# A change to a kernel

A Trainium2 kernel in raw Bass. Each change is traced through the code before it is run; then its result is given, and at the end why.

## The inputs

The reference program's inputs, by name, type and shape:

~~~text
r_dense_features: float32 [512, 128]
ids: int32 [512, 26]
tbl_0: float32 [1000, 128]
tbl_1: float32 [1000, 128]
tbl_2: float32 [125000, 128]
tbl_3: float32 [1000, 128]
tbl_4: float32 [12500, 128]
tbl_5: float32 [12500, 128]
tbl_6: float32 [1000, 128]
tbl_7: float32 [1250, 128]
tbl_8: float32 [1000, 128]
tbl_9: float32 [12500, 128]
tbl_10: float32 [12500, 128]
tbl_11: float32 [1000, 128]
tbl_12: float32 [1000, 128]
tbl_13: float32 [1250, 128]
tbl_14: float32 [1000, 128]
tbl_15: float32 [1000, 128]
tbl_16: float32 [1000, 128]
tbl_17: float32 [12500, 128]
tbl_18: float32 [1000, 128]
tbl_19: float32 [12500, 128]
tbl_20: float32 [1000, 128]
tbl_21: float32 [1250, 128]
tbl_22: float32 [1250, 128]
tbl_23: float32 [1250, 128]
tbl_24: float32 [12500, 128]
tbl_25: float32 [1250, 128]
W_top1: float32 [607, 512]
b_top1: float32 [512]
W_top2: float32 [512, 256]
b_top2: float32 [256]
W_top3: float32 [256, 1]
~~~

## The kernel

This version passes the check below. Lines that stand in the diff are not repeated here, as marked.

~~~python
from contextlib import ExitStack
import numpy as np
import concourse.bass as bass
from concourse import mybir
P = 128
QUAD = 32
# ... lines 7 to 20 stand in the diff
RCHUNKS = 8
PADDED = P * RCHUNKS
RAW_BUFS = 3
# ... lines 24 to 54 stand in the diff
    with ExitStack() as ctx:
        def sb(name, shape, dt=fp32):
            return ctx.enter_context(nc.sbuf_tensor(name, shape, dt))
        def pb(name, cols):
            return ctx.enter_context(nc.psum_tensor(name, [P, cols], fp32))
        def sem(name):
            return ctx.enter_context(nc.semaphore(name))
        ids_sb = sb("ids_sb", [P, TILES * SPARSE], i32)
        oh_ids_rows = sb("oh_ids_rows", [ONEHOTS, BATCH], i32)
        oh_ids_r = sb("oh_ids_r", [ONEHOTS, BATCH], fp32r)
        row_pick = sb("row_pick", [ONEHOTS, ONEHOTS, P], fp32r)
        rowno_i = sb("rowno_i", [P, RCHUNKS], i32)
        rowno = sb("rowno", [P, RCHUNKS])
        minus_rowno = sb("minus_rowno", [P, RCHUNKS])
        id_off = sb("id_off", [P, RCHUNKS - DVE_CHUNKS, BATCH])
        table_sb = sb("table_sb", [P, RAW_BUFS, RCHUNKS * DIM])
        table_hi = sb("table_hi", [P, SPLIT_BUFS, RCHUNKS * DIM], fp32r)
# ... lines 72 to 82 stand in the diff
        b1_sb = sb("b1_sb", [P, N1])
        b2_sb = sb("b2_sb", [P, N2])
        h1 = sb("h1", [P, N1, P])
        h2 = sb("h2", [P, N2, P])
        y_sb = sb("y_sb", [1, BATCH])
        ident = sb("ident", [P, P])
        fill_ps = [pb(f"fill_ps{i}", BANK) for i in range(2)]
        gram_ps = [pb(f"gram_ps{i}", 2 * BANK) for i in range(2)]
        h1_ps = pb("h1_ps", BANK)
        h2_ps = pb("h2_ps", BANK)
        ids_in = sem("ids_in")
        dense_in = sem("dense_in")
        table_in = [sem(f"table_in{k}") for k in range(ONEHOTS)]
        oh_rows_in = sem("oh_rows_in")
        oh_rows_ready = sem("oh_rows_ready")
        row_pick_ready = sem("row_pick_ready")
        rowno_int = sem("rowno_int")
        minus_ready = sem("minus_ready")
        rowno_ready = sem("rowno_ready")
        hi_ready = sem("hi_ready")
        lo_ready = sem("lo_ready")
        ids_for_dve = sem("ids_for_dve")
        ids_for_act = sem("ids_for_act")
        onehot_dve = sem("onehot_dve")
        onehot_act = sem("onehot_act")
# ... lines 108 to 113 stand in the diff
        small_in = sem("small_in")
# ... lines 115 to 121 stand in the diff
        fill_read = [sem(f"fill_read{i}") for i in range(2)]
        gram_ready = sem("gram_ready")
# ... lines 124 to 129 stand in the diff
        h2_ready = sem("h2_ready")
        y_psum = sem("y_psum")
        y_ready = sem("y_ready")
        out_done = sem("out_done")
        block = ctx.enter_context(nc.Block())
        def fill_no(t, g):
            return 1 + t * len(GROUPS) + g
        def dve_reads(t, g):
            return fill_no(t, g) % 2 == 0
        def fills_of_bank(bank, upto):
            return (upto - bank + 1) // 2
        def transposed(n):
            return n // 2 + 1
        def lookup_ps(k):
# ... lines 144 to 174 stand in the diff
            def load_table(k):
                if k >= RAW_BUFS:
                    sp.wait_ge(hi_ready, k - RAW_BUFS + 1)
                    sp.wait_ge(lo_ready, k - RAW_BUFS + 1)
                rows = tables[ONEHOT_TABLES[k]].rearrange("(p c) d -> p (c d)", c=RCHUNKS)
                sp.dma_start(table_sb[:, k % RAW_BUFS, :], rows).then_inc(table_in[k], 16)
            sp.dma_start(ids_sb[:, :], ids).then_inc(ids_in, 16)
            load_table(0)
            load_table(1)
            sp.dma_start(dense_sb[:, :, :], dense.rearrange("(t p) d -> p t d", p=P)).then_inc(dense_in, 16)
            for k in range(2, 7):
                load_table(k)
            sp.dma_start(w_dense_sb[:, :, :], w_dense).then_inc(w_dense_in, 16)
            sp.dma_start(w3_sb[:, :], w3).then_inc(small_in, 16)
            sp.dma_start(b1_sb[:, :], b1).then_inc(small_in, 16)
            sp.dma_start(b2_sb[:, :], b2).then_inc(small_in, 16)
            for k in range(7, ONEHOTS):
                load_table(k)
            sp.dma_start(w_inter_sb[:, :, :], w_inter).then_inc(w_inter_in, 16)
            sp.dma_start(w2_sb[:, :, :], w2.rearrange("(k p) n -> p k n", p=P)).then_inc(w2_in, 16)
            sp.wait_ge(y_ready, TILES)
            sp.dma_start(out.rearrange("b a -> a b"), y_sb[:, :]).then_inc(out_done, 16)
            sp.wait_ge(out_done, 16)
        @block.gpsimd
        def _(pool):
            pool.memset(ident[:, :], 0.0).then_inc(ident_zero, 1)
            pool.iota(rowno_i[:, :], pattern=[[1, RCHUNKS]], base=0, channel_multiplier=RCHUNKS) \
                .then_inc(rowno_int, 1)
            pool.wait_ge(ident_zero, 1)
            pool.affine_select(out=ident[:, :], in_=ident[:, :], compare_op=ALU.not_equal, fill=1.0,
                               base=0, pattern=[[-1, P]], channel_multiplier=1).then_inc(ident_ready, 1)
            pool.wait_ge(ids_in, 16)
            for t in range(TILES):
                if t >= ROW_BUFS:
                    for bank in range(2):
                        pool.wait_ge(filled[bank], fills_of_bank(bank, fill_no(t - ROW_BUFS, len(GROUPS) - 1) + 1))
                for g, group in enumerate(GROUPS):
                    for pos in group:
# ... lines 213 to 219 stand in the diff
        def _(act):
# ... lines 221 to 227 stand in the diff
                if not dve_reads(t, g):
# ... lines 229 to 242 stand in the diff
            def hidden2(t):
                act.wait_ge(h2_psum, t + 1)
                for n in range(N2):
                    nc.scalar.activation(h2[:, n, :], h2_ps[:, n * P:(n + 1) * P], ACT.Relu,
                                         bias=b2_sb[:, n:n + 1]).then_inc(h2_ready, 1)
            def high_parts(k):
                act.wait_ge(table_in[k], 16)
                if k >= SPLIT_BUFS:
                    act.wait_ge(onehot_used, RCHUNKS * (k - SPLIT_BUFS + 1))
                nc.scalar.activation(table_hi[:, k % SPLIT_BUFS, :], table_sb[:, k % RAW_BUFS, :], ACT.Copy).then_inc(hi_ready, 1)
            act.wait_ge(rowno_int, 1)
            nc.scalar.activation(minus_rowno[:, :], rowno_i[:, :], ACT.Copy, scale=-1.0).then_inc(minus_ready, 1)
            act.wait_ge(oh_rows_in, 16)
            nc.scalar.activation(oh_ids_r[:, :], oh_ids_rows[:, :], ACT.Copy).then_inc(oh_rows_ready, 1)
            high_parts(0)
            act.wait_ge(minus_ready, 1)
            for k in range(ONEHOTS):
                act.wait_ge(ids_for_act, k + 1)
                if k >= 1:
                    act.wait_ge(onehot_act, (RCHUNKS - DVE_CHUNKS) * k)
                for c in range(DVE_CHUNKS, RCHUNKS):
                    nc.scalar.activation(id_off[:, c - DVE_CHUNKS, :], h2_ps[:, :], ACT.Abs,
                                         bias=minus_rowno[:, c:c + 1]).then_inc(id_off_ready, 1)
                if k >= 2:
                    act.wait_ge(onehot_used, RCHUNKS * (k - 1))
                act.wait_ge(id_off_ready, (RCHUNKS - DVE_CHUNKS) * (k + 1))
                nc.scalar.activation(onehot[:, k % 2, DVE_CHUNKS:, :], id_off[:, :, :], ACT.Relu, bias=1.0, scale=-1.0) \
                    .then_inc(onehot_act, RCHUNKS - DVE_CHUNKS)
                if k + 1 < ONEHOTS:
                    high_parts(k + 1)
# ... lines 273 to 296 stand in the diff
        def _(dve):
            def fill_to_featT(t, g):
                n = fill_no(t, g)
# ... lines 300 to 310 stand in the diff
                    nc.vector.tensor_scalar(h1[:, n, :], layer1_ps(t, n), b1_sb[:, n:n + 1], 0.0,
                                            ALU.add, ALU.max).then_inc(h1_ready, 1)
            def scores(t):
# ... lines 314 to 320 stand in the diff
                .then_inc(row_pick_ready, 1)
            dve.wait_ge(rowno_int, 1)
            nc.vector.tensor_copy(rowno[:, :], rowno_i[:, :]).then_inc(rowno_ready, 1)
            dve.wait_ge(rowno_ready, 1)
            for k in range(ONEHOTS):
# ... lines 326 to 337 stand in the diff
                if k >= 1:
                    for t, g in AFTER_LOOKUP[k - 1]:
# ... lines 340 to 361 stand in the diff
        def _(pe):
            def lookup(k):
                if k >= 4:
                    pe.wait_ge(lookup_read, k // 2 * 2 - 2)
                pe.wait_ge(lo_ready, k + 1)
                pe.wait_ge(hi_ready, k + 1)
                for c in range(RCHUNKS):
                    rows = slice(c * DIM, (c + 1) * DIM)
                    if c < DVE_CHUNKS:
                        pe.wait_ge(onehot_dve, DVE_CHUNKS * k + c + 1)
                    else:
                        pe.wait_ge(onehot_act, (RCHUNKS - DVE_CHUNKS) * (k + 1))
                    nc.tensor.matmul(lookup_ps(k), table_hi[:, k % SPLIT_BUFS, rows], onehot[:, k % 2, c, :],
                                     start=(c == 0), stop=False)
                    last = nc.tensor.matmul(lookup_ps(k), table_lo[:, k % SPLIT_BUFS, rows], onehot[:, k % 2, c, :],
                                            start=False, stop=(c == RCHUNKS - 1))
                    last.then_inc(onehot_used, 1)
            def spread_ids(k):
                if k == 0:
                    pe.wait_ge(row_pick_ready, 1)
                    pe.wait_ge(oh_rows_ready, 1)
                else:
                    pe.wait_ge(onehot_dve, DVE_CHUNKS * k)
                nc.tensor.matmul(h1_ps[:, :], row_pick[:, k, :], oh_ids_r[:, :], start=True, stop=True) \
                    .then_inc(ids_for_dve, 1)
                if k > 0:
                    pe.wait_ge(id_off_ready, (RCHUNKS - DVE_CHUNKS) * k)
                nc.tensor.matmul(h2_ps[:, :], row_pick[:, k, :], oh_ids_r[:, :], start=True, stop=True) \
                    .then_inc(ids_for_act, 1)
            def fill(t, g):
                n = fill_no(t, g)
                pe.wait_ge(rows_in[t][g], 16 * len(GROUPS[g]))
                if n >= 2:
# ... lines 395 to 453 stand in the diff
                if t > 0:
                    pe.wait_ge(y_ready, t)
                for half in range(2):
                    if half == 0 or t < LAST:
                        pe.wait_ge(h1_ready, N1 * t + (half + 1) * N1 // 2)
                    else:
                        pe.wait_ge(h1_act, N1 // 2)
                    for n in range(N2):
                        for k in range(half * N1 // 2, (half + 1) * N1 // 2):
                            last = nc.tensor.matmul(h2_ps[:, n * P:(n + 1) * P], w2_sb[:, k, n * P:(n + 1) * P],
                                                    h1[:, k, :], start=(n == 0 and k == 0), stop=(k == N1 - 1),
                                                    skip_group_check=True)
                last.then_inc(h2_psum, 1)
            def layer3(t):
                if t == 0:
                    pe.wait_ge(small_in, 48)
                pe.wait_ge(h2_ready, N2 * (t + 1))
                for k in range(N2):
                    last = nc.tensor.matmul(h2_ps[0:1, N2 * P:(N2 + 1) * P], w3_sb[:, k:k + 1], h2[:, k, :],
                                            start=(k == 0), stop=(k == N2 - 1))
                last.then_inc(y_psum, 1)
            spread_ids(0)
            for k in range(ONEHOTS):
                if k + 1 < ONEHOTS:
                    spread_ids(k + 1)
                lookup(k)
                if k == 0:
                    pe.wait_ge(ident_ready, 1)
                    pe.wait_ge(dense_in, 16)
                    for t in range(TILES):
                        last = nc.tensor.transpose(fill_ps[0][:, t * P:(t + 1) * P], dense_sb[:, t, :], ident[:, :])
# ... lines 485 to 521 stand in the diff
    import concourse.bacc as _bacc
    from concourse import mybir as _mybir
    from concourse.bass_utils import run_bass_kernel_spmd as _run
    arr = {k: _np.ascontiguousarray(v) for k, v in inputs.items()}
    w1 = arr["W_top1"]
    data = {
        "dense": arr["r_dense_features"],
        "ids": _np.ascontiguousarray(arr["ids"].reshape(TILES, P, SPARSE).transpose(1, 0, 2).reshape(P, -1)),
        **{f"tbl_{n}": arr[f"tbl_{n}"] for n in range(SPARSE) if n not in ONEHOT_TABLES},
        **{f"tbl_{n}": _np.concatenate([arr[f"tbl_{n}"], _np.zeros((PADDED - ROWS, DIM), arr[f"tbl_{n}"].dtype)])
           for n in ONEHOT_TABLES},
        "oh_ids": _np.ascontiguousarray(arr["ids"][:, list(ONEHOT_TABLES)].T),
        "w_inter": first_layer_layout(w1),
        "w_dense": _np.ascontiguousarray(_np.stack([w1[:DIM], w1[-DIM:]], axis=1)),
        "b1": _np.ascontiguousarray(arr["b_top1"].reshape(N1, P).T),
        "w2": arr["W_top2"],
        "b2": _np.ascontiguousarray(arr["b_top2"].reshape(N2, P).T),
        "w3": _np.ascontiguousarray(arr["W_top3"].reshape(N2, P).T),
    }
    nc = _bacc.Bacc("TRN2", target_bir_lowering=False, num_devices=1)
    ap = {k: nc.dram_tensor(k, v.shape, _mybir.dt.from_np(v.dtype), kind="ExternalInput").ap()
          for k, v in data.items()}
    out = nc.dram_tensor("scores", (BATCH, 1), _mybir.dt.float32, kind="ExternalOutput").ap()
    tower(nc, ap["dense"], ap["ids"], ap["oh_ids"], [ap[f"tbl_{n}"] for n in range(SPARSE)], ap["w_inter"], ap["w_dense"],
          ap["b1"], ap["w2"], ap["b2"], ap["w3"], out)
    r = _run(nc, [data], core_ids=[0])
    return r.results[0]["scores"]
~~~

## The check

Each version is built for the chip and then run in the instruction-level simulator with its race detector on. The run must end, and the outputs must be finite and agree with the reference within bounds. A version can fail by a data race, a semaphore race, a deadlock, NaN or inf, wrong values, a read of memory that it has not written, or a refusal by the build. The simulator fills memory that was never written with NaN and refuses most reads of bytes that still belong to an earlier tile.

## Change 1, to the kernel above

~~~diff
--- before.py
+++ after.py
@@ -7,14 +7,10 @@
 BATCH, DIM, SPARSE = 512, 128, 26
 FEATS = SPARSE + 1
 TILES = BATCH // P
-SLOTS = P // 4
 HID1, HID2 = 512, 256
 N1, N2 = HID1 // P, HID2 // P
-COLS = FEATS - 1
-CHUNKS = -(-COLS // 4)
 BANK = 512
-SLOTS_PER_BANK = 16
-GROUP = 4
+LAST = TILES - 1
 ONEHOT_TABLES = (0, 1, 3, 6, 8, 11, 12, 14, 15, 16)
 ONEHOTS = len(ONEHOT_TABLES)
 ROWS = 1000
@@ -24,31 +20,27 @@
 ROW_BUFS = 3
 SPLIT_BUFS = 3
 DVE_CHUNKS = 6
-DVE_STEP = 3
-FIELD_AT = [0] + [1 + n for n in ONEHOT_TABLES] + [1 + n for n in range(SPARSE) if n not in ONEHOT_TABLES]
-GATHERED = list(range(1 + ONEHOTS, FEATS))
-GROUPS = [[g for g in range(4 * c + 1, 4 * c + 5) if g in GATHERED] for c in range(CHUNKS)]
-GROUPS = [group for group in GROUPS if group]
-LAST = TILES - 1
-LAST_CUT = 5
-STAGES = [(t, 0, CHUNKS) for t in range(LAST)] + [(LAST, 0, LAST_CUT), (LAST, LAST_CUT, CHUNKS)]
-BESIDE = (3, 0, 0, 2)
-AFTER_LOOKUP = [[(0, 0), (0, 1)], [(0, 2)], [(0, 3), (0, 4)], [(1, 0)], [(1, 1)], [(1, 2)], [(1, 3), (1, 4)],
-                [(2, 0)], [(2, 1)], [(2, 2)]]
-EARLY = [fill for fills in AFTER_LOOKUP for fill in fills]
-L1_AFTER, L3_AFTER = 0, 2
-def last_position(c1):
-    return min(4 * c1, COLS)
-def copies(stage):
-    _, c0, c1 = STAGES[stage]
-    return 2 * min(4, last_position(c1) - 4 * c0)
-def copies_done(stage):
-    return sum(copies(u) for u in range(stage + 1))
-def groups_of_stage(stage):
-    t, c0, c1 = STAGES[stage]
-    return [g for g, group in enumerate(GROUPS) if 4 * c0 < group[-1] <= last_position(c1)]
-def chunk_rows(c):
-    return QUAD * (min(4, COLS - 4 * c) - 1) + FEATS - 1
+SLOTS = 32
+DENSE_SLOT = 2
+PAIR_SLOTS = ((4, 7), (9, 10), (0, 1), (3, 5), (6, 8))
+COPIED = (2, 4, 7, 9, 10)
+FIRST_GATHERED = 1 + ONEHOTS
+GROUP = 4
+GROUPS = [range(p, p + GROUP) for p in range(FIRST_GATHERED, FEATS, GROUP)]
+FIELD_AT = {DENSE_SLOT: 0}
+FIELD_AT.update(zip([slot for pair in PAIR_SLOTS for slot in pair], [1 + n for n in ONEHOT_TABLES]))
+FIELD_AT.update(zip(range(FIRST_GATHERED, FEATS), [1 + n for n in range(SPARSE) if n not in ONEHOT_TABLES]))
+ZCHUNKS = 4
+CUT = (3, 9, 16, 22)
+ABOVE = ((0, 6, 7, 13), (3, 5, 8, 10), (11, 12, 15, 16), (14, 17, 18, 21))
+BELOW = ((13, 19, 20, 26), (22, 23, 24, 25), (0, 1, 3, 4), (5, 6, 8, 9))
+ZCOPIES = 2 * len(CUT)
+AFTER_LOOKUP = [[(0, 0)], [(0, 1)], [(0, 2)], [(0, 3)], [], [(1, 0)], [(1, 1)], [(1, 2)], [(1, 3)], [(2, 0)]]
+def quads(cols):
+    a, b, c, d = cols
+    if a + d == b + c:
+        return a, c - a, b - a
+    raise ValueError(cols)
 def tower(nc, dense, ids, oh_ids, tables, w_inter, w_dense, b1, w2, b2, w3, out):
     fp32, fp32r, i32 = mybir.dt.float32, mybir.dt.float32r, mybir.dt.int32
     ALU, ACT = mybir.AluOpType, mybir.ActivationFunctionType
@@ -72,11 +64,11 @@
         table_lo = sb("table_lo", [P, SPLIT_BUFS, RCHUNKS * DIM], fp32r)
         onehot = sb("onehot", [P, 2, RCHUNKS, BATCH], fp32r)
         dense_sb = sb("dense_sb", [P, TILES, DIM])
-        gathered = sb("gathered", [P, ROW_BUFS, len(GATHERED), DIM])
-        featT = sb("featT", [P, BATCH, FEATS])
+        gathered = sb("gathered", [P, ROW_BUFS, FEATS - FIRST_GATHERED, DIM])
+        featT = sb("featT", [P, BATCH, SLOTS])
         denseT = sb("denseT", [P, BATCH])
-        zT = sb("zT", [P, CHUNKS, BATCH])
-        w_inter_sb = sb("w_inter_sb", [P, CHUNKS, HID1])
+        zT = sb("zT", [P, ZCHUNKS, BATCH])
+        w_inter_sb = sb("w_inter_sb", [P, ZCHUNKS, HID1])
         w_dense_sb = sb("w_dense_sb", [P, 2, HID1])
         w2_sb = sb("w2_sb", [P, N1, HID2])
         w3_sb = sb("w3_sb", [P, N2])
@@ -108,6 +100,7 @@
         id_off_ready = sem("id_off_ready")
         onehot_used = sem("onehot_used")
         lookup_read = sem("lookup_read")
+        copied = sem("copied")
         w_inter_in = sem("w_inter_in")
         w_dense_in = sem("w_dense_in")
         w2_in = sem("w2_in")
@@ -115,7 +108,6 @@
         rows_in = [[sem(f"rows_in{t}_{g}") for g in range(len(GROUPS))] for t in range(TILES)]
         ident_zero = sem("ident_zero")
         ident_ready = sem("ident_ready")
-        zT_zeroed = sem("zT_zeroed")
         dsum_ready = sem("dsum_ready")
         denseT_ready = sem("denseT_ready")
         filled = [sem(f"filled{i}") for i in range(2)]
@@ -124,6 +116,7 @@
         z_dve = sem("z_dve")
         z_act = sem("z_act")
         h1_psum = sem("h1_psum")
+        h1_psum_last = sem("h1_psum_last")
         h1_ready = sem("h1_ready")
         h1_act = sem("h1_act")
         h2_psum = sem("h2_psum")
@@ -144,31 +137,24 @@
             return gram_ps[k // 2 % 2][:, k % 2 * BANK:k % 2 * BANK + BATCH]
         def lookup_pair(pair):
             return gram_ps[pair % 2][:, :].rearrange("d (f b) -> d b f", f=2)
+        def pair_target(pair, slots):
+            return featT[:, :, slots[0]:slots[1] + 1:slots[1] - slots[0]]
         def group_source(bank, g):
-            n = len(GROUPS[g])
-            return fill_ps[bank][:, 0:n * P].rearrange("d (f b) -> d b f", f=n)
+            return fill_ps[bank][:, :].rearrange("d (f b) -> d b f", f=GROUP)
         def group_target(t, g):
             first = GROUPS[g][0]
-            return featT[:, t * P:(t + 1) * P, first:first + len(GROUPS[g])]
-        def z_source(stage, j, q):
-            _, c0, c1 = STAGES[stage]
-            rows = last_position(c1)
-            view = gram_ps[stage % 2][QUAD * j:QUAD * j + rows, :].rearrange("i (k w) -> i k w", k=2)
-            view = view[:, :, 0:SLOTS_PER_BANK * COLS].rearrange("i k (s g) -> i k s g", g=COLS)
-            return view[:, :, :, 4 * c0 + q:rows:4].rearrange("i k s c -> i c k s")
-        def z_target(stage, j, q):
-            t, c0, c1 = STAGES[stage]
-            rows = last_position(c1)
-            c1 = c0 + len(range(4 * c0 + q, rows, 4))
-            b0 = t * P + j * SLOTS
-            return zT[QUAD * q:QUAD * q + rows, c0:c1, b0:b0 + SLOTS].rearrange("i c (k s) -> i c k s", k=2)
-        def transposed_early(t, g):
-            return (t, g) in EARLY
-        def quadrants(stage):
-            return range(copies(stage) // 2)
+            return featT[:, t * P:(t + 1) * P, first:first + GROUP]
+        def z_source(t, j, cols, rows):
+            first, outer, inner = quads(cols)
+            at = gram_ps[t % 2][QUAD * j:QUAD * j + rows, first:first + 1]
+            return bass.AP(tensor=at.tensor, offset=at.offset,
+                           ap=[at.ap[0], [outer, 2], [inner, 2], [SLOTS, QUAD]])
+        def z_target(t, j, q, rows):
+            b0 = t * P + j * QUAD
+            return zT[QUAD * q:QUAD * q + rows, :, b0:b0 + QUAD].rearrange("i (c e) s -> i c e s", c=2)
         def layer1_ps(t, n):
             if t == LAST and n >= N1 // 2:
-                return gram_ps[len(STAGES) % 2][:, (n - N1 // 2) * P:(n - N1 // 2 + 1) * P]
+                return gram_ps[(LAST + 1) % 2][:, (n - N1 // 2) * P:(n - N1 // 2 + 1) * P]
             return h1_ps[:, n * P:(n + 1) * P]
         @block.sync
         def _(sp):
@@ -213,7 +199,7 @@
                         table = FIELD_AT[pos] - 1
                         col = t * SPARSE + table
                         pool.indirect_dma_start(
-                            out=gathered[:, t % ROW_BUFS, pos - GATHERED[0], :], out_offset=None, in_=tables[table],
+                            out=gathered[:, t % ROW_BUFS, pos - FIRST_GATHERED, :], out_offset=None, in_=tables[table],
                             in_offset=bass.IndirectOffsetOnAxis(ap=ids_sb[:, col:col + 1], axis=0),
                         ).then_inc(rows_in[t][g], 16)
         @block.scalar
@@ -221,7 +207,11 @@
             act.dma_start(oh_ids_rows[:, :], oh_ids).then_inc(oh_rows_in, 16)
             def pair_to_featT(pair):
                 act.wait_ge(onehot_used, RCHUNKS * 2 * (pair + 1))
-                nc.scalar.activation(featT[:, :, 1 + 2 * pair:3 + 2 * pair], lookup_pair(pair), ACT.Copy) \
+                if PAIR_SLOTS[pair][0] in COPIED:
+                    copy = FEATS + COPIED.index(PAIR_SLOTS[pair][0])
+                    nc.scalar.activation(pair_target(pair, (copy, copy + 1)), lookup_pair(pair), ACT.Copy) \
+                        .then_inc(copied, 1)
+                nc.scalar.activation(pair_target(pair, PAIR_SLOTS[pair]), lookup_pair(pair), ACT.Copy) \
                     .then_inc(lookup_read, 2)
             def fill_to_featT(t, g):
                 n = fill_no(t, g)
@@ -229,14 +219,18 @@
                     act.wait_ge(filled[n % 2], transposed(n))
                     nc.scalar.activation(group_target(t, g), group_source(n % 2, g), ACT.Copy) \
                         .then_inc(fill_read[n % 2], 1)
-            def products_to_zT(stage):
-                act.wait_ge(gram_ready, stage + 1)
-                for j in (2, 3):
-                    for q in quadrants(stage):
-                        nc.scalar.activation(z_target(stage, j, q), z_source(stage, j, q), ACT.Copy) \
-                            .then_inc(z_act, 1)
+            def products_to_zT(t, half):
+                j = 2 * half + 1
+                act.wait_ge(gram_ready, 2 * t + half + 1)
+                for q in range(4):
+                    nc.scalar.activation(z_target(t, j, q, QUAD), z_source(t, j, BELOW[q], QUAD), ACT.Copy) \
+                        .then_inc(z_act, 1)
+                for q in range(4):
+                    act.wait_ge(z_act, ZCOPIES * (2 * t + half) + q + 1)
+                    nc.scalar.activation(z_target(t, j, q, CUT[q]), z_source(t, j, ABOVE[q], CUT[q]), ACT.Copy) \
+                        .then_inc(z_act, 1)
             def hidden1_last_half():
-                act.wait_ge(h1_psum, LAST + 2)
+                act.wait_ge(h1_psum_last, 1)
                 for n in range(N1 // 2, N1):
                     nc.scalar.activation(h1[:, n, :], layer1_ps(LAST, n), ACT.Relu, bias=b1_sb[:, n:n + 1]) \
                         .then_inc(h1_act, 1)
@@ -273,24 +267,32 @@
                 if k == 1:
                     act.wait_ge(filled[0], 1)
                     nc.scalar.activation(denseT[:, :], fill_ps[0][:, :], ACT.Copy).then_inc(denseT_ready, 1)
-                    nc.scalar.activation(featT[:, :, 0], fill_ps[0][:, :], ACT.Copy).then_inc(fill_read[0], 1)
+                    nc.scalar.activation(featT[:, :, FEATS], fill_ps[0][:, :], ACT.Copy).then_inc(copied, 1)
+                    nc.scalar.activation(featT[:, :, DENSE_SLOT], fill_ps[0][:, :], ACT.Copy).then_inc(fill_read[0], 1)
                 if k >= 2 and k % 2 == 0:
                     pair_to_featT(k // 2 - 1)
                 if k >= 1:
                     for t, g in AFTER_LOOKUP[k - 1]:
                         fill_to_featT(t, g)
+            pair_to_featT(ONEHOTS // 2 - 1)
             for t, g in AFTER_LOOKUP[ONEHOTS - 1]:
                 fill_to_featT(t, g)
-            pair_to_featT(ONEHOTS // 2 - 1)
             act.wait_ge(small_in, 48)
-            act.wait_ge(zT_zeroed, 2)
-            for stage, (t, c0, c1) in enumerate(STAGES):
-                for g in groups_of_stage(stage):
-                    if not transposed_early(t, g):
-                        fill_to_featT(t, g)
-                products_to_zT(stage)
-                if t > 0 and c0 == 0:
-                    hidden2(t - 1)
+            products_to_zT(0, 0)
+            products_to_zT(0, 1)
+            products_to_zT(1, 0)
+            products_to_zT(1, 1)
+            for g in (1, 2, 3):
+                fill_to_featT(2, g)
+            hidden2(0)
+            products_to_zT(2, 0)
+            products_to_zT(2, 1)
+            hidden2(1)
+            for g in range(len(GROUPS)):
+                fill_to_featT(3, g)
+            hidden2(2)
+            products_to_zT(3, 0)
+            products_to_zT(3, 1)
             hidden1_last_half()
             hidden2(LAST)
         @block.vector
@@ -300,11 +302,14 @@
                 if dve_reads(t, g):
                     dve.wait_ge(filled[0], transposed(n))
                     nc.vector.tensor_copy(group_target(t, g), group_source(0, g)).then_inc(fill_read[0], 1)
-            def products_to_zT(stage):
-                dve.wait_ge(gram_ready, stage + 1)
-                for j in (0, 1):
-                    for q in quadrants(stage):
-                        nc.vector.tensor_copy(z_target(stage, j, q), z_source(stage, j, q)).then_inc(z_dve, 1)
+            def products_to_zT(t, half):
+                j = 2 * half
+                dve.wait_ge(gram_ready, 2 * t + half + 1)
+                for q in range(4):
+                    nc.vector.tensor_copy(z_target(t, j, q, QUAD), z_source(t, j, BELOW[q], QUAD)).then_inc(z_dve, 1)
+                for q in range(4):
+                    dve.wait_ge(z_dve, ZCOPIES * (2 * t + half) + q + 1)
+                    nc.vector.tensor_copy(z_target(t, j, q, CUT[q]), z_source(t, j, ABOVE[q], CUT[q])).then_inc(z_dve, 1)
             def hidden1(t):
                 dve.wait_ge(h1_psum, t + 1)
                 for n in range(N1 // 2 if t == LAST else N1):
@@ -314,7 +319,6 @@
                 dve.wait_ge(y_psum, t + 1)
                 nc.vector.tensor_copy(y_sb[0:1, t * P:(t + 1) * P], h2_ps[0:1, N2 * P:(N2 + 1) * P]) \
                     .then_inc(y_ready, 1)
-            nc.vector.memset(zT[:, :, 0:LAST * P], 0.0).then_inc(zT_zeroed, 1)
             dve.wait_ge(ident_ready, 1)
             of_pick = [ONEHOTS, ONEHOTS, P]
             nc.vector.tensor_copy(row_pick[:, :, :], ident[0:ONEHOTS, 0:ONEHOTS].unsqueeze(2).to_broadcast(of_pick)) \
@@ -326,12 +330,11 @@
                 dve.wait_ge(ids_for_dve, k + 1)
                 if k >= 2:
                     dve.wait_ge(onehot_used, RCHUNKS * (k - 1))
-                for c in range(0, DVE_CHUNKS, DVE_STEP):
-                    of_step = [P, DVE_STEP, BATCH]
-                    nc.vector.tensor_tensor(onehot[:, k % 2, c:c + DVE_STEP, :],
-                                            h1_ps[:, :].unsqueeze(1).to_broadcast(of_step),
-                                            rowno[:, c:c + DVE_STEP].unsqueeze(2).to_broadcast(of_step),
-                                            ALU.is_equal).then_inc(onehot_dve, DVE_STEP)
+                of_chunks = [P, DVE_CHUNKS, BATCH]
+                nc.vector.tensor_tensor(onehot[:, k % 2, 0:DVE_CHUNKS, :],
+                                        h1_ps[:, :].unsqueeze(1).to_broadcast(of_chunks),
+                                        rowno[:, 0:DVE_CHUNKS].unsqueeze(2).to_broadcast(of_chunks),
+                                        ALU.is_equal).then_inc(onehot_dve, DVE_CHUNKS)
                 dve.wait_ge(hi_ready, k + 1)
                 nc.vector.tensor_tensor(table_lo[:, k % SPLIT_BUFS, :], table_sb[:, k % RAW_BUFS, :],
                                         table_hi[:, k % SPLIT_BUFS, :].bitcast(fp32), ALU.subtract).then_inc(lo_ready, 1)
@@ -340,22 +343,28 @@
                         fill_to_featT(t, g)
             for t, g in AFTER_LOOKUP[ONEHOTS - 1]:
                 fill_to_featT(t, g)
-            nc.vector.memset(zT[:, :, LAST * P:], 0.0).then_inc(zT_zeroed, 1)
             dve.wait_ge(w_dense_in, 16)
             nc.vector.tensor_tensor(w_dense_sb[:, 0, :], w_dense_sb[:, 0, :], w_dense_sb[:, 1, :], ALU.add) \
                 .then_inc(dsum_ready, 1)
             dve.wait_ge(small_in, 48)
-            dve.wait_ge(zT_zeroed, 2)
-            for stage, (t, c0, c1) in enumerate(STAGES):
-                for g in groups_of_stage(stage):
-                    if not transposed_early(t, g):
-                        fill_to_featT(t, g)
-                    if t > 1 and g == L3_AFTER:
-                        scores(t - 2)
-                if t > 0 and c0 == 0:
-                    hidden1(t - 1)
-                products_to_zT(stage)
-            scores(LAST - 1)
+            products_to_zT(0, 0)
+            products_to_zT(0, 1)
+            products_to_zT(1, 0)
+            products_to_zT(1, 1)
+            hidden1(0)
+            for g in (1, 2, 3):
+                fill_to_featT(2, g)
+            products_to_zT(2, 0)
+            products_to_zT(2, 1)
+            hidden1(1)
+            scores(0)
+            hidden1(2)
+            for g in range(len(GROUPS)):
+                fill_to_featT(3, g)
+            products_to_zT(3, 0)
+            products_to_zT(3, 1)
+            scores(1)
+            scores(2)
             hidden1(LAST)
             scores(LAST)
         @block.tensor
@@ -395,59 +404,54 @@
                     pe.wait_ge(fill_read[n % 2], n // 2)
                 for i, pos in enumerate(GROUPS[g]):
                     last = nc.tensor.transpose(fill_ps[n % 2][:, i * P:(i + 1) * P],
-                                               gathered[:, t % ROW_BUFS, pos - GATHERED[0], :], ident[:, :])
+                                               gathered[:, t % ROW_BUFS, pos - FIRST_GATHERED, :], ident[:, :])
                 last.then_inc(filled[n % 2], 1)
             def fills_in_featT(upto):
                 for bank in range(2):
                     pe.wait_ge(fill_read[bank], fills_of_bank(bank, upto))
-            def products_start(stage):
-                t, c0, c1 = STAGES[stage]
-                fills_in_featT(fill_no(t, groups_of_stage(stage)[-1]) + 1)
-                if stage == 0:
-                    pe.wait_ge(lookup_read, ONEHOTS)
-                if stage >= 2:
-                    pe.wait_ge(z_dve, copies_done(stage - 2))
-                    pe.wait_ge(z_act, copies_done(stage - 2))
-            def products(stage, part):
-                t, c0, c1 = STAGES[stage]
-                rows, first = last_position(c1), 4 * c0
-                for s in range(part * SLOTS // N1, (part + 1) * SLOTS // N1):
-                    col = BANK * (s // SLOTS_PER_BANK) + COLS * (s % SLOTS_PER_BANK)
-                    for j in range(4):
-                        b = t * P + j * SLOTS + s
-                        last = nc.tensor.matmul(
-                            gram_ps[stage % 2][QUAD * j:QUAD * j + rows, col + first:col + rows],
-                            featT[:, b, 0:rows], featT[:, b, 1 + first:1 + rows], start=True, stop=True)
-                if part == N1 - 1:
+            def products(t, part):
+                half, later = divmod(part, 2)
+                if part == 0:
+                    fills_in_featT(fill_no(t, len(GROUPS) - 1) + 1)
+                    if t == 0:
+                        pe.wait_ge(lookup_read, ONEHOTS)
+                        pe.wait_ge(copied, len(COPIED) // 2 + 1)
+                    if t >= 2:
+                        pe.wait_ge(z_dve, 2 * ZCOPIES * (t - 1))
+                        pe.wait_ge(z_act, 2 * ZCOPIES * (t - 1))
+                for s in range(later * QUAD // 2, (later + 1) * QUAD // 2):
+                    for j in (2 * half, 2 * half + 1):
+                        b = t * P + j * QUAD + s
+                        last = nc.tensor.matmul(gram_ps[t % 2][QUAD * j:QUAD * (j + 1), SLOTS * s:SLOTS * s + FEATS],
+                                                featT[:, b, :], featT[:, b, 0:FEATS], start=True, stop=True)
+                if later:
                     last.then_inc(gram_ready, 1)
-            def layer1_start(stage):
-                t, c0, c1 = STAGES[stage]
-                if stage == 0:
+            def layer1_dense(t):
+                if t == 0:
                     pe.wait_ge(dsum_ready, 1)
                     pe.wait_ge(denseT_ready, 1)
+                if t > 0:
+                    pe.wait_ge(h1_ready, N1 * t)
+                if t == LAST:
+                    pe.wait_ge(z_dve, 2 * ZCOPIES * LAST)
+                    pe.wait_ge(z_act, 2 * ZCOPIES * LAST)
+                for n in range(N1):
+                    nc.tensor.matmul(layer1_ps(t, n), w_dense_sb[:, 0, n * P:(n + 1) * P], denseT[:, t * P:(t + 1) * P],
+                                     start=(n == 0 or (t == LAST and n == N1 // 2)), stop=False, skip_group_check=True)
+            def layer1(t, n):
+                if t == 0 and n == 0:
                     pe.wait_ge(w_inter_in, 16)
-                pe.wait_ge(z_dve, copies_done(stage))
-                pe.wait_ge(z_act, copies_done(stage))
-                if t > 0 and c0 == 0:
-                    pe.wait_ge(h1_ready, N1 * t)
-            def layer1(stage, n):
-                t, c0, c1 = STAGES[stage]
-                tile = slice(t * P, (t + 1) * P)
-                units = slice(n * P, (n + 1) * P)
-                if c0 == 0:
-                    nc.tensor.matmul(layer1_ps(t, n), w_dense_sb[:, 0, units], denseT[:, tile],
-                                     start=(n == 0 or (t == LAST and n == N1 // 2)),
-                                     stop=False, skip_group_check=True)
-                for c in range(c0, c1):
-                    k = chunk_rows(c)
-                    last = nc.tensor.matmul(layer1_ps(t, n), w_inter_sb[0:k, c, units], zT[0:k, c, tile],
-                                            start=False, stop=(c == CHUNKS - 1), skip_group_check=True)
-                if c1 == CHUNKS and (n == N1 - 1 or (t == LAST and n == N1 // 2 - 1)):
+                if n == 0:
+                    pe.wait_ge(z_dve, 2 * ZCOPIES * (t + 1))
+                    pe.wait_ge(z_act, 2 * ZCOPIES * (t + 1))
+                for c in range(ZCHUNKS):
+                    last = nc.tensor.matmul(layer1_ps(t, n), w_inter_sb[:, c, n * P:(n + 1) * P],
+                                            zT[:, c, t * P:(t + 1) * P],
+                                            start=False, stop=(c == ZCHUNKS - 1), skip_group_check=True)
+                if n == (N1 // 2 if t == LAST else N1) - 1:
                     last.then_inc(h1_psum, 1)
-            def layer1_before(stage):
-                layer1_start(stage)
-                for n in range(N1 - BESIDE[stage]):
-                    layer1(stage, n)
+                elif n == N1 - 1:
+                    last.then_inc(h1_psum_last, 1)
             def layer2(t):
                 if t == 0:
                     pe.wait_ge(w2_in, 16)
@@ -485,37 +489,51 @@
                     last.then_inc(filled[0], 1)
                 for t, g in AFTER_LOOKUP[k]:
                     fill(t, g)
-            for stage, (t, c0, c1) in enumerate(STAGES):
-                for g in groups_of_stage(stage):
-                    if not transposed_early(t, g):
-                        fill(t, g)
-                    if t > 0 and g == L1_AFTER:
-                        layer1_before(stage - 1)
-                    if t > 1 and g == L3_AFTER:
-                        layer3(t - 2)
-                if t == LAST and c0 > 0:
-                    layer1_before(stage - 1)
-                products_start(stage)
-                for part in range(N1):
-                    if stage > 0 and part >= N1 - BESIDE[stage - 1]:
-                        layer1(stage - 1, part)
-                    products(stage, part)
-                if t > 0 and c0 == 0:
-                    layer2(t - 1)
-            layer3(LAST - 1)
-            layer1_start(len(STAGES) - 1)
+            for part in range(4):
+                products(0, part)
+            for part in range(4):
+                products(1, part)
+            layer1_dense(0)
             for n in range(N1):
-                layer1(len(STAGES) - 1, n)
+                layer1(0, n)
+            for g in (1, 2, 3):
+                fill(2, g)
+            layer2(0)
+            layer1_dense(1)
+            for part in range(4):
+                products(2, part)
+                layer1(1, part)
+            layer3(0)
+            layer2(1)
+            layer1_dense(2)
+            for n in range(N1):
+                layer1(2, n)
+            for g in range(len(GROUPS)):
+                fill(3, g)
+            layer3(1)
+            layer2(2)
+            for part in range(4):
+                products(3, part)
+            layer3(2)
+            layer1_dense(LAST)
+            for n in range(N1):
+                layer1(LAST, n)
             layer2(LAST)
             layer3(LAST)
 def first_layer_layout(w1):
-    w = np.zeros((P, CHUNKS, HID1), w1.dtype)
-    for g in range(1, FEATS):
-        c, q = divmod(g - 1, 4)
-        for i in range(g):
-            lo, hi = sorted((FIELD_AT[i], FIELD_AT[g]))
-            pair = lo * FEATS - lo * (lo + 1) // 2 + (hi - lo - 1)
-            w[QUAD * q + i, c] = w1[DIM + pair]
+    w = np.zeros((P, ZCHUNKS, HID1), w1.dtype)
+    placed = set()
+    for q in range(4):
+        for c in range(ZCHUNKS):
+            for r in range(QUAD):
+                column = ABOVE[q][c] if r < CUT[q] else BELOW[q][c]
+                other = r if r < FEATS else COPIED[r - FEATS]
+                lo, hi = sorted((FIELD_AT[column], FIELD_AT[other]))
+                if lo != hi and (lo, hi) not in placed:
+                    placed.add((lo, hi))
+                    pair = lo * FEATS - lo * (lo + 1) // 2 + (hi - lo - 1)
+                    w[QUAD * q + r, c] = w1[DIM + pair]
+    assert len(placed) == FEATS * (FEATS - 1) // 2
     return w
 def kernel(**inputs):
     import numpy as _np
~~~

### Trace

1. Hunks in order.
   - Constants: SLOTS 32, slot maps, GROUPS, ABOVE/BELOW/CUT, AFTER_LOOKUP; STAGES removed.
   - Buffers: featT [P,512,32], zT and w_inter_sb with 4 chunks, gathered the same width.
   - Semaphores: `copied` and `h1_psum_last` added, `zT_zeroed` removed.
   - Views: pair_target, group_source, z_source (hand-built AP), z_target, layer1_ps.
   - Pool: index base renamed.
   - ACT: extra copies into featT, a two-pass products_to_zT, a new tail order.
   - DVE: one is_equal per table, memsets removed, a new tail order.
   - PE: products by halves, layer1 split in two, a new tail order.
   - Host: first_layer_layout.

2. Space per partition: featT +10240 B, zT −6144, w_inter_sb −6144, net −2048. PSUM stays 2+4+1+1 = 8 banks. rows_in falls from 20 to 16 semaphores. This fits.

3. Are all 32 slots of featT written before the products? Pairs write 4,7 / 9,10 / 0,1 / 3,5 / 6,8; dense writes 2; groups write 11..26. Copies: dense goes to 27, COPIED.index(4)=1 gives 28,29, and index(9)=3 gives 30,31. `copied` reaches 3 = 5//2+1, and PE waits for it and for `lookup_read` 10. Closed by `pe.wait_ge(copied, len(COPIED) // 2 + 1)`.

4. The AP `[outer, 2], [inner, 2], [SLOTS, QUAD]`: cols (0,6,7,13) give first 0, outer 7, inner 6, hence 0,6,7,13. The other seven also satisfy a+d = b+c: 13, 27, 35, 39, 47, 4, 14. The largest column is 26+31*32 = 1018 of 1024, and each matmul writes 27 columns of its slot and 32 rows. Steps are in the free dimension only and dim 0 is kept, which is the partition rule in the Trainium skill's "SBUF — State Buffer". Target shape [rows,2,2,32] matches.

5. Does the layout place all 351 pairs? Column rows: 0 has {0-2,16-26,copies}; 1 and 4 have {16-26,copies}; 3 has {0-8,16-26,copies}; 5 and 8 have {0-8,22-26,copies}; 6 has {0-2,22-26,copies}; 7 has {0-2}; 9 has {22-26,copies}; 10 has {0-8}; 11,12,15,16 have {0-15}; 13 has all; 14,17,18,21 have {0-21}; 19,20,26 have {3-26,copies}; 22-25 have {9-26,copies}. Copies are {2,4,7,9,10}. Hard pairs: (6,7) is column 6 copy 7, (9,10) column 9 copy 10, (2,9) column 9 copy 2, (7,22) column 22 copy 7, (4,6) column 6 copy 4, (15,16) column 16 row 15. Walking each slot against all higher ones leaves no gap, so the assertion holds. The `placed` set keeps duplicates at zero weight.

6. zT without a memset: BELOW fills 32 rows of every quadrant, and ABOVE then overwrites CUT rows after `wait_ge(z_dve, ZCOPIES * (2 * t + half) + q + 1)`. At t=0 half=0 q=0 that is 1; at t=3 half=1 q=3 it is 8*7+4 = 60 of 64. Every byte is written and the two writes are ordered.

7. PE writes quadrants 2,3 of a bank while DVE and ACT read quadrants 0,1. The Trainium skill's "PSUM — Partial Sum Buffer" states that different quadrants of one bank run clean, and that a `first_mm` clears only the quadrants written. DVE takes j=2*half and ACT takes j=2*half+1, again different quadrants. No conflict here.

8. One-hot: one instruction increments `onehot_dve` by 6. lookup(k) waits 6k+c+1 ≤ 6k+6, and spread_ids waits 6k. Both are met. Fills n=1..9 run in the lookups: n=2 waits fill_read[0] 1 (dense), n=9 waits fill_read[1] 4 (n=1,3,5,7). ACT's last pair copy now precedes reading n=9; it needs only `onehot_used` 80, and PE's lookup(9) precedes fill(2,0). No cycle.

9. Tail, first part.
   - PE runs products(0), products(1), layer1_dense(0), layer1(0), fills n=10,11,12, layer2(0). DVE runs z(0), z(1), hidden1(0), then reads n=10 and 12. ACT runs z(0), z(1), reads n=11, then hidden2(0). Fill n=12 waits fill_read[0] 6, which is DVE's read of n=10 after hidden1(0), whose `h1_psum` 1 is already given. Passes.
   - PE then runs layer1_dense(1) (h1_ready 4), products(2) with layer1(1) (z 32), and layer3(0) (h2_ready 2).
   - layer2(1) waits `y_ready` 1. DVE gives it by scores(0), after z(2) (gram_ready 5,6) and hidden1(1) (h1_psum 2), all supplied by PE earlier. Passes.

10. Tail, second part. PE: layer1_dense(2) needs h1_ready 8, and layer1(2) needs z 48; both are met. Fills n=13..16: n=15 waits ACT's read of 13 after hidden2(1), and n=16 waits DVE's read of 14 after hidden1(2). Met. layer3(1) waits h2_ready 4, met, and gives y_psum 2.

11. Next on PE is layer2(2), before `products(3, part)`. Can its `pe.wait_ge(y_ready, t)` with t=2 be met? The increment is in scores: `nc.vector.tensor_copy(y_sb...)` with `.then_inc(y_ready,1)`. Only scores(0) has run, so `y_ready` is 1. scores(1) stands on DVE here:
    `products_to_zT(3, 0)`, `products_to_zT(3, 1)`, `scores(1)`, `scores(2)`.
    The first of these executes `dve.wait_ge(gram_ready, 2 * t + half + 1)` = 7. Increments so far are two per tile for tiles 0,1,2, hence 6. The seventh comes from products(3, 1), which PE issues after layer2(2).

12. Does anything else break the cycle? `y_ready` is otherwise only waited on (layer2 and the sync output at 4), and `gram_ready` is incremented only in products. The DVE queue is in order, so scores(1) cannot pass the wait for 7. PE cannot pass its wait for 2 to reach products(3). The removed code had `scores(t - 2)` inside the fill loop at g == L3_AFTER, before that stage's products_to_zT; the new order lost that placement.

13. ACT joins the stall: hidden2(2) waits `h2_psum` 3 from layer2(2). The SP queue waits `y_ready` 4. No timing choice changes these counts.

14. Remaining places: layer1_ps(3, n≥2) uses gram_ps[0] after z 48, sound by itself. The weight tables and views hold. The one fault found is the cycle PE (y_ready 2) → DVE (gram_ready 7) → PE, certain on every schedule. Forecast: the run never ends and is reported as a deadlock.

Verdict before the run: it deadlocks (chance of passing: 3 in 100).

### Result

The version deadlocked.

~~~text
DeadlockException: Deadlock detected!
simulate(): machine quiescent with 29 timeline(s) still parked — deadlock:
  core 0 I-1652: parked on SemWait { wait: SyncWait { sync_type: semaphore, id: 166, ant_name: Some("y_ready"), wait_mode: sem_ge_imm, wait_value: Some(2), wait_reg: None }, receive_overhead_ns: 12 }
  core 0 I-1850: parked on SemWait { wait: SyncWait { sync_type: semaphore, id: 96, ant_name: Some("barrier_Pool_Activation_PE_DVE_SP_gather"), wait_mode: sem_ge_imm, wait_value: Some(4), wait_reg: None }, receive_overhead_ns: 8 }
  core 0 I-510: parked on SemWait { wait: SyncWait { sync_type: semaphore, id: 163, ant_name: Some("h2_psum"), wait_mode: sem_ge_imm, wait_value: Some(3), wait_reg: None }, receive_overhead_ns: 8 }
[cut]
~~~

## Trying a fix

Steps 11 to 13 found this cycle: I-1652, parked on `y_ready` at wait value 2, is PE in layer2(2). I-510, parked on `h2_psum` at 3, is ACT in hidden2(2). I-1850 is parked on a gather barrier. The message is cut there.

~~~diff
--- before.py
+++ after.py
@@ -362,7 +362,7 @@
             for g in range(len(GROUPS)):
                 fill_to_featT(3, g)
+            scores(1)
             products_to_zT(3, 0)
             products_to_zT(3, 1)
-            scores(1)
             scores(2)
             hidden1(LAST)
~~~

scores(1) needs `y_psum` 2, which layer3(1) gives before layer2(2). DVE's reads of fills 14 and 16 precede it, so PE can reach layer3(1). `y_ready` then becomes 2 and products(3) can run. scores(2) needs layer3(2), which follows products(3), so it stays late; `y_ready` 3 is only needed by layer2(3). No count or space changes. The residual risk is a data race or wrong weight placement that the deadlock hid. Chance of passing: 91 in 100.

The patched version passed the check.

The run confirms the cure in the simulator; the patched version was not run on a chip. It adds no order beyond the need: the tile 3 copies need `gram_ready` 7, which already lies behind layer2(2) and so behind scores(1). Nothing of the change is given up. Another place to mend is PE: `layer2(2)` after the `products(3, part)` loop breaks the same cycle by the counts, though no run tested it.

## Why change 1 failed

The rule comes from the code: a wait must not stand ahead of work on which its own increment depends. Before the change, `scores(t - 2)` ran in the fill loop before that stage's `products_to_zT`, and PE issued `products(stage, part)` before `layer2(t - 1)`.

A chip would hang as well: the Trainium skill's "Debugging Trainium Hangs" names unsatisfiable semaphore waits as a cause of hangs.

The trace in hindsight. Steps 11 and 12 decided it, and they hold. Step 13 is borne out by the parked `h2_psum` 3.

Step 10's buffer-reuse edge, n = 16 waiting for DVE's read of n = 14, also bounds the repair: `scores(1)` has to stay behind that read as long as `layer3(1)` stands after the fills. The patched version respects it. It keeps the slot maps, the two-pass copies and the quadrant split, so steps 3 to 7 stand as far as the simulator goes. No second fault showed.

To carry over. When a stage loop is unrolled into hand-ordered calls on several engines, write the semaphore value at each wait and check that its increment does not sit behind work the waiting engine issues later. When one call is moved, recheck the buffer-reuse waits on both sides of its new place, as with `scores(1)` and the fill of n = 16.
